# Convolutions, linear attention and a mixture of experts over image pairs

A Trainium2 kernel in raw Bass, and a series of changes to it. Each change is traced through the code, then its result is given.

The kernel takes the 16 images as 8 pairs, two images of 64 channels on 128 partitions, with 3136 pixels cut into seven chunks of 448. Each engine runs its own program: SP moves data between DRAM and on-chip memory, PE fills five PSUM areas `A` to `E`, ScalarE and DVE empty them, and Pool multiplies and splits operands. After a setup that lays out the weights, a loop over pairs runs the normalisation, the convolutions, the attention and the gate, storing `Y` to `t_keep` and the gate weights to `w_keep`; a final phase runs the experts and adds their output. Order between engines comes only from semaphores wrapped in `Signal`, whose thresholds are a setup count plus a fixed number of increments per pair. `room`, `filled` and `emptied` turn the list of uses of each PSUM area into such thresholds.

## The inputs

The reference program's inputs, by name, type and shape:

~~~text
x: float32 [16, 64, 56, 56]
L0_conv_w2: float32 [64, 64, 1, 3]
L0_conv_p6w: float32 [1, 64, 7, 1]
L0_conv_w7: float32 [64, 1, 1, 5]
L0_conv_w8: float32 [64, 1, 5, 5]
L0_conv_p9w: float32 [1, 1, 7, 64]
L1_attn_mask: bool [4, 2048]
L1_attn_wq_w: float32 [1024, 64]
L1_attn_wq_b: float32 [1024]
L1_attn_wk_w: float32 [1024, 64]
L1_attn_wk_b: float32 [1024]
L1_attn_wv_w: float32 [1024, 64]
L1_attn_wv_b: float32 [1024]
L1_attn_dense_w: float32 [64, 1024]
L1_attn_dense_b: float32 [64]
L1_ffn_gate_w: float32 [32, 64]
L1_ffn_gate_b: float32 [32]
L1_ffn_weight1: float32 [32, 65, 256]
L1_ffn_weight2: float32 [32, 257, 64]
~~~

## The kernel

This version passes the check below. Parts that the changes do not touch are left out, as marked.

~~~python
import concourse.bass as bass
from concourse import mybir
from contextlib import ExitStack
F32, F16, BF16 = mybir.dt.float32, mybir.dt.float16, mybir.dt.bfloat16
ALU = mybir.AluOpType
ACT = mybir.ActivationFunctionType
AX = mybir.AxisListType
P = 128
IMAGES, C, H, W = 16, 64, 56, 56
S = H * W
PAIRS = IMAGES // 2
HEADS = 16
FEAT = HEADS * C
NCHUNK = FEAT // P
ROWS = 8
PIX = ROWS * W
NPIX = S // PIX
TILES = (S + P - 1) // P
LAST = S - (TILES - 1) * P
GROUP = 8
GROUPS = [(g, min(GROUP, TILES - g)) for g in range(0, TILES, GROUP)]
SUB = PIX // 4
STEPS = 2 * NPIX
EXPERTS, HIDDEN = 32, 256
PADH, PITCH = H + 8, W + 6
GSIZE = 4 + PADH * PITCH + 8
PADH2, PADW2 = H + 6, W + 4
SPLIT = PITCH // 2
COLS = SPLIT + 6
HALFP = 2 * H
COLGROUPS = [(g, min(GROUP, COLS - g)) for g in range(0, COLS, GROUP)]
DROWS = C + HEADS
LN_EPS, GN_EPS, DEN_EPS = 1e-5, 1e-5, 1e-5
def tile_rows(t):
    return LAST if t == TILES - 1 else P
class Signal:
    def __init__(self, sem, per_pair, setup=0, unit=1):
        self.sem, self.per, self.setup, self.unit = sem, per_pair, setup, unit
    def first(self, n):
        return self.sem, n * self.unit
    def at(self, pair, n):
        return self.sem, pair * (self.per * self.unit) + (self.setup + n) * self.unit
    def after(self, n):
        return self.sem, (self.setup + PAIRS * self.per + n) * self.unit
def program(nc, x, w2, p6w, w7, w8, p9w, wq_w, wq_b, wk_w, wk_b, wv_w, wv_b, dense_w, dense_b,
            gate_w, gate_b, weight1, weight2, ident_c, avg_c, mask_c, cst_c, cs_c,
            out, t_keep, w_keep, o_keep):
    ctx = ExitStack()
    with ctx:
        ctx.enter_context(nc.allow_non_contiguous_dma(reason="small weights"))
        def sb(name, shape, dtype=F32):
            return ctx.enter_context(nc.sbuf_tensor(name, shape, dtype))
        def signal(name, per_pair=0, setup=0, unit=1):
            return Signal(ctx.enter_context(nc.semaphore(name)), per_pair, setup, unit)
        arena = sb("arena", [P, S + GSIZE + PADH2 * PADW2 + COLS * P])
        at0 = 0
        def carve(n):
            nonlocal at0
            at0 += n
            return arena[:, at0 - n:at0]
        X = carve(S)
        G = carve(GSIZE)
        def g_window(row, col, rows):
            at = 4 + row * PITCH + col
            return G[:, at:at + rows * PITCH].rearrange("p (h w) -> p h w", w=PITCH)[:, :, 0:W]
        T2 = carve(PADH2 * PADW2).rearrange("p (h w) -> p h w", w=PADW2)
        cols_flat = carve(COLS * P)
        UCOL = cols_flat.rearrange("p (j c) -> p j c", c=P)
        E = cols_flat[:, 0:2 * FEAT].rearrange("p (b f) -> p b f", b=2)
        KT = cols_flat[:, 2 * FEAT:4 * FEAT].rearrange("p (b f) -> p b f", b=2)
        EW = cols_flat[0:C, 0:S]
        Y = sb("Y", [P, S])
        R1 = sb("R1", [P, NCHUNK * PIX])
        R2 = sb("R2", [P, NCHUNK * PIX])
        YT = R1[:, 0:TILES * P].rearrange("p (t c) -> p t c", c=P)
        YG = R1[:, 0:TILES * P].rearrange("p (g c) -> p g c", c=C)
        SQ = R2[:, 0:TILES * P].rearrange("p (g c) -> p g c", c=C)
        UHL = R2[:, 0:TILES * P].bitcast(F16).rearrange("p (g s c) -> p g s c", s=2, c=C)
        Q = [r[:, :].rearrange("p (c n) -> p c n", n=PIX) for r in (R1, R2)]
        LG = R2[0:C, 0:S]
        plane = sb("plane", [P, S])
        UTS = [plane[:, i * S // 2:(i + 1) * S // 2].bitcast(F16) for i in range(2)]
        U2 = plane[:, :]
        small = sb("small", [P, 4 * FEAT + 2 * NCHUNK * DROWS])
        AT = [small[:, i * FEAT:(i + 1) * FEAT] for i in range(2)]
        MW = [small[:, (2 + i) * FEAT:(3 + i) * FEAT].rearrange("p (c o) -> p c o", o=P) for i in range(2)]
        KKF = [small[:, 4 * FEAT + i * NCHUNK * DROWS:4 * FEAT + (i + 1) * NCHUNK * DROWS] for i in range(2)]
        KK = [k.rearrange("p (c m) -> p c m", m=DROWS) for k in KKF]
        L2 = small[0:C, 0:S]
        WT = small[:, S + 32:S + 32 + TILES * C].rearrange("p (t e) -> p t e", e=C)
        EQ = sb("EQ", [P, 2, PIX])
        WKH, WKL, WQH, WQL = (sb(n, [P, FEAT], F16) for n in ("WKH", "WKL", "WQH", "WQL"))
        BD = sb("BD", [P, HEADS, P + 2])
# ... lines 94 to 98 left out
        SELB = sb("SELB", [P, 4, HEADS, C], BF16)
        CST = sb("CST", [P, S])
        CS = sb("CS", [P, TILES, 2])
        IDN = sb("IDN", [P, P])
        IDH = sb("IDH", [P, P], F16)
        AVG = sb("AVG", [P, P])
        SEL = sb("SEL", [P, 2, HEADS])
        FOLD = sb("FOLD", [P, C])
        GWT = sb("GWT", [P, C])
        UA = sb("UA", [P, 2, 2, C])
        DS = sb("DS", [DROWS, PIX])
        OS = sb("OS", [P, PIX])
        RR = sb("RR", [P, 2, SUB])
        RS3 = sb("RS3", [P, 3, SUB], BF16)
        PT = sb("PT", [C + 1, EXPERTS, IMAGES])
# ... lines 114 to 116 left out
        DBC = sb("DBC", [P, 1])
        GBC = sb("GBC", [C, 1])
        EPS = sb("EPS", [P, 1])
        NEG1 = sb("NEG1", [P, 1])
        BS = sb("BS", [P, NPIX, 6])
        MV = sb("MV", [P, 8])
        ST = sb("ST", [P, 4, 2 * TILES])
        MX = sb("MX", [C, 12])
        ps = {a: ctx.enter_context(nc.psum_tensor(f"ps_{a}", [P, 512 * (2 if a in "ABC" else 1)], F32))
              for a in "ABCDE"}
        turn = [0]
        def misc():
            turn[0] += 1
            return "ABC"[turn[0] % 3]
        setup_uses = [(k, misc()) for k in ("wk", "wq", "wd", "vd", "w2", "gw")]
        pair_uses = [("gmean", misc()), ("gvar", misc())]
        pair_uses += [(("t2", n), misc()) for n in range(NPIX)]
# ... lines 134 to 139 left out
            pair_uses += [(("kp", i, t), "AB"[t % 2]) for t in range(TILES)]
            pair_uses += [(("kv", 0, 0), "C")] if i == 0 else [(("kv", 1, 0), "D"), (("kv", 1, 1), "E")]
        pair_uses += [(("m", i, g), misc()) for i in range(2) for g in range(2)]
        for s in range(STEPS):
            pair_uses += [(("qp", s, cc), "AB"[cc % 2]) for cc in range(4)]
            pair_uses += [(("den", s), "E"), (("dsum", s), "C")]
            pair_uses += [(("rb", s, cc), "C") for cc in range(4)] + [(("out", s), "D"), (("fold", s), "C")]
        pair_uses += [(("yt2", g), misc()) for g in range(len(GROUPS))]
        pair_uses += [(("u2", g), misc()) for g in range(len(GROUPS))]
        pair_uses += [(("lg", n), misc()) for n in range(NPIX)]
        pair_uses += [(("wt", g), misc()) for g in range(2)] + [("pool", "D")]
        final_uses = [("hid", "A")] + [(("eo", g), "BC"[g % 2]) for g in range(2)]
        final_uses += [(("add", q, n), "ABC"[(q * NPIX + n) % 3]) for q in range(PAIRS) for n in range(NPIX)]
        order = {}
        totals = {}
        for phase, uses in (("setup", setup_uses), ("pair", pair_uses), ("final", final_uses)):
            count = dict.fromkeys("ABCDE", 0)
            for key, a in uses:
                count[a] += 1
                order[key] = (a, phase, count[a])
            totals[phase] = count
        filled_s = {a: signal(f"ps_{a}_filled", totals["pair"][a], totals["setup"][a]) for a in "ABCDE"}
        emptied_s = {a: signal(f"ps_{a}_emptied", totals["pair"][a], totals["setup"][a] + (a in "DE"))
                     for a in "ABCDE"}
        def value(signals, key, pair, less):
            a, phase, n = order[key]
            sig = signals[a]
            if phase == "setup":
                return sig.first(n - less)
            return sig.at(pair, n - less) if phase == "pair" else sig.after(n - less)
        def room(key, pair=None):
            return value(emptied_s, key, pair, 1)
        def filled(key, pair=None):
            return value(filled_s, key, pair, 0)
        def emptied(key, pair=None):
            return value(emptied_s, key, pair, 0)
        def last_uses(which, keys, pair=None):
            return list({order[k][0]: which(k, pair) for k in keys}.values())
        def products_done(k, pair):
            i, t = divmod(k, TILES)
            if t == TILES - 1:
                return filled(("kv", i, i), pair)
            return kv_used.at(pair, k + 1 - i)
        def passed(eng):
            eng.sem_inc(waits_passed.sem, 1)
        def area(key):
            return ps[order[key][0]]
        def fill(key):
            return filled_s[order[key][0]].sem, 1
        def empty(key):
            return emptied_s[order[key][0]].sem, 1
        loaded = signal("loaded", setup=1, unit=16 * 27)
        zeroed = signal("zeroed", setup=1)
        vstep = signal("vstep", per_pair=VSTEPS, setup=VSETUP)
        prepared = signal("prepared", setup=4)
        x_loaded = signal("x_loaded", 1, unit=16)
        stats = signal("stats", NPIX)
        gn_sums = signal("gn_sums", 1)
        g_ready = signal("g_ready", 1)
        centred1 = signal("centred1", 1, setup=1)
        centred2 = signal("centred2", 1)
        squared = signal("squared", 2)
        sums = signal("sums", 2)
        std = signal("std", 2)
        un_ready = signal("un_ready", 2)
        u_high = signal("u_high", 1)
        u_split = signal("u_split", 1)
        ua_ready = signal("ua_ready", 2 * TILES)
        e_ready = signal("e_ready", 2 * TILES)
        kv_used = signal("kv_used", 2 * (TILES - 1))
        eq_ready = signal("eq_ready", 4 * STEPS)
        gstep = signal("gstep", 3 * STEPS)
        split_ready = signal("split_ready", STEPS)
        t_stored = signal("t_stored", 1, setup=1, unit=16)
        lmax_ready = signal("lmax_ready", 1)
        l2_ready = signal("l2_ready", 1)
        exp_ready = signal("exp_ready", 2)
        w_ready = signal("w_ready", 1)
        w_stored = signal("w_stored", 1, unit=16)
        experts_loaded = signal("experts_loaded", unit=16 * 3)
        o_stored = signal("o_stored", unit=16)
        waits_passed = signal("waits_passed")
        ones_ready = signal("ones_ready")
        od_zeroed = signal("od_zeroed")
        od_loaded = signal("od_loaded", unit=32)
        last_t = [signal(f"last_t{b}", unit=16) for b in range(2)]
        last_w = [signal(f"last_w{b}", unit=16) for b in range(2)]
        last_out = [signal(f"last_out{b}", unit=16) for b in range(2)]
        x_v = x.rearrange("n c h w -> (n c) (h w)")
        out_v = out.rearrange("n c h w -> (n c) (h w)")
        WNAT = {n: v[:, 0:NCHUNK * P].rearrange("p (c s d) -> p c s d", s=2, d=C)
                for n, v in (("k", R1), ("q", R2), ("v", plane))}
        WB = {n: v[:, NCHUNK * P:NCHUNK * P + NCHUNK] for n, v in (("k", R1), ("q", R2), ("v", plane))}
        DN = Y[0:C, 0:FEAT]
        W2N = Y[:, FEAT:FEAT + 3 * C].rearrange("p (i k) -> p i k", k=3)
        W2B = Y[:, 1216:1216 + 3 * P].rearrange("p (k s i) -> p k s i", k=3, s=2)
        GWB = Y[0:C, 1600:1600 + P]
        P9N = Y[:, 1728:1728 + 7 * C].rearrange("p (k b) -> p k b", k=7)
        MASK = Y[:, 2176:2176 + P]
        WDT = Y[:, 2304:2304 + NCHUNK * C].rearrange("p (c o) -> p c o", o=C)
# ... lines 240 to 243 left out
        HID = R1[:, 0:2 * EXPERTS * IMAGES].rearrange("p (a e b) -> p a e b", a=2, b=IMAGES)
        EO = R2[0:IMAGES, 0:EXPERTS * C].rearrange("p (e o) -> p e o", o=C)
        ONES = R2[0:1, EXPERTS * C:EXPERTS * C + IMAGES]
        OD = small[0:C, 0:PAIRS * P].rearrange("p (q o) -> p q o", o=P)
        LT = [Y[:, :], arena[:, 0:S]]
        LW = [plane[0:C, :], CST[0:C, :]]
        block = ctx.enter_context(nc.Block())
        @block.sync
        def _(sp):
            loads = [(IDN[:], ident_c), (AVG[:], avg_c), (MASK, mask_c), (CST[:], cst_c), (CS[:], cs_c)]
            for n, w, b in (("k", wk_w, wk_b), ("q", wq_w, wq_b), ("v", wv_w, wv_b)):
                loads += [(WNAT[n][:, :, 0, :], w.rearrange("(c p) d -> p c d", p=P)),
                          (WB[n], b.rearrange("(c p) -> p c", p=P))]
            loads += [(DN, dense_w)]
            for i in range(2):
                half = slice(i * C, (i + 1) * C)
                loads += [(W2N[half], w2.rearrange("o i a k -> o i (a k)")),
                          (P6[half], p6w.rearrange("a c k b -> c (a k b)")),
                          (W8C[half], w8.rearrange("c a k l -> c (a k l)")),
                          (W7C[half], w7.rearrange("c a b k -> c (a b k)")),
                          (DBC[half], dense_b.rearrange("(c a) -> c a", a=1)),
                          (GBC[i * EXPERTS:(i + 1) * EXPERTS], gate_b.rearrange("(e a) -> e a", a=1))]
            loads += [(P9N, bass.AP(p9w.tensor, p9w.offset, [[0, P], [C, 7], [1, C]]))]
            sp.sem_inc(t_stored.sem, 16)
            for dst, src in loads:
                sp.dma_start(dst, src).then_inc(loaded.sem, 16)
            sp.wait_ge(*zeroed.first(1))
            for i in range(2):
                sp.dma_start(GWB[i * EXPERTS:(i + 1) * EXPERTS, i * C:(i + 1) * C],
                             gate_w).then_inc(loaded.sem, 16)
            assert len(loads) + 2 == loaded.unit // 16, len(loads)
            with sp.Fori(0, PAIRS) as pair:
                sp.wait_ge(*centred1.at(pair, 0))
                sp.dma_start(X, x_v[bass.ds(pair * P, P), :]).then_inc(x_loaded.sem, 16)
                sp.wait_ge(*emptied(("fold", STEPS - 1), pair))
                sp.dma_start(t_keep[bass.ds(pair * P, P), :], Y[:, :]).then_inc(t_stored.sem, 16)
                sp.wait_ge(*w_ready.at(pair, 1))
                sp.dma_start(w_keep[bass.ds(pair * C, C), :], EW).then_inc(w_stored.sem, 16)
            sp.wait_ge(*w_stored.after(0))
            sp.wait_ge(*emptied("pool", PAIRS - 1))
            sp.dma_start(W1S, weight1.rearrange("e d h -> d e h")).then_inc(experts_loaded.sem, 16)
            for a in range(2):
                sp.dma_start(W2S[:, a], weight2[:, a * P:(a + 1) * P, :].rearrange("e h o -> h e o"))\
                    .then_inc(experts_loaded.sem, 16)
            sp.dma_start(B2S, weight2[:, HIDDEN:HIDDEN + 1, :].rearrange("e a o -> a e o"))\
                .then_inc(o_stored.sem, 16)
# ... lines 290 to 298 left out
            for q in range(PAIRS):
# ... lines 300 to 304 left out
                else:
                    sp.wait_ge(*emptied("hid"))
                sp.wait_ge(*t_stored.after(0))
                sp.dma_start(LT[b], t_keep[q * P:(q + 1) * P, :]).then_inc(last_t[b].sem, 16)
                sp.dma_start(LW[b], w_keep[q * C:(q + 1) * C, :]).then_inc(last_w[b].sem, 16)
# ... lines 310 to 319 left out
        def _(pool):
            pool.memset(arena[:, :], 0.0)
            pool.memset(small[:, :], 0.0)
            pool.memset(BD[:, :, :], 0.0)
            pool.memset(W2B, 0.0)
            pool.memset(GWB, 0.0)
# ... lines 326 to 329 left out
            with pool.Fori(0, PAIRS) as pair:
                pool.wait_ge(*un_ready.at(pair, 1))
                for i in range(2):
                    for t in range(TILES):
                        k = i * TILES + t
                        if k >= 2:
                            pool.wait_ge(*products_done(k - 2, pair))
                        r = tile_rows(t)
                        pool.tensor_tensor(
                            out=UA[0:r, k % 2], op=ALU.mult,
                            in0=YG[0:r, 2 * t + i:2 * t + i + 1, :].broadcast_to([r, 2, C]),
                            in1=CS[0:r, t, :].unsqueeze(2).broadcast_to([r, 2, C]),
                        ).then_inc(ua_ready.sem, 1)
                for s in range(STEPS):
                    pool.wait_ge(*emptied(("dsum", s), pair))
                    if s >= 1:
                        pool.wait_ge(*filled(("rb", s - 1, 3), pair))
                    passed(pool)
                    pool.tensor_copy(RS3[:, 0], RR[:, 0]).then_inc(gstep.sem, 1)
                    pool.wait_ge(*gstep.at(pair, 3 * s + 1))
                    pool.tensor_tensor(out=RR[:, 1], in0=RR[:, 0], in1=RS3[:, 0], op=ALU.subtract)\
                        .then_inc(gstep.sem, 1)
                    pool.wait_ge(*gstep.at(pair, 3 * s + 2))
                    passed(pool)
                    pool.tensor_copy(RS3[:, 1], RR[:, 1]).then_inc(gstep.sem, 1)
                    pool.wait_ge(*gstep.at(pair, 3 * s + 3))
                    pool.tensor_tensor(out=RS3[:, 2], in0=RR[:, 1], in1=RS3[:, 1], op=ALU.subtract)\
                        .then_inc(split_ready.sem, 1)
            pool.wait_ge(*emptied("pool", PAIRS - 1))
            pool.memset(OD, 0.0).then_inc(od_zeroed.sem, 1)
        @block.scalar
        def _(act):
            act.wait_ge(*zeroed.first(1))
            act.wait_ge(*loaded.first(1))
            with act.Fori(0, PAIRS) as pair:
                act.wait_ge(*filled("gvar", pair))
                act.activation(MV[:, 6:7], area("gvar")[:, 0:1], ACT.Sqrt, bias=EPS[:, 0:1])\
                    .then_inc(*empty("gvar"))
                for n in range(NPIX):
                    act.wait_ge(*filled(("t2", n), pair))
                    act.activation(T2[:, 3 + n * ROWS:3 + (n + 1) * ROWS, 2:2 + W],
                                   area(("t2", n))[:, 0:PIX].rearrange("p (h w) -> p h w", w=W),
                                   ACT.Copy).then_inc(*empty(("t2", n)))
                for g, (j, m) in enumerate(COLGROUPS):
                    act.wait_ge(*filled(("ucol", g), pair))
                    act.activation(UCOL[0:HALFP, j:j + m, :],
                                   area(("ucol", g))[0:HALFP, 0:m * P].rearrange("p (j c) -> p j c", c=P),
                                   ACT.Copy).then_inc(*empty(("ucol", g)))
                def layer_norm(which, uses, centred):
                    for g, (t, m) in enumerate(GROUPS):
                        act.wait_ge(*filled((uses, g), pair))
                        r = P if m > 1 else LAST
                        act.activation(YT[0:r, t:t + m, :],
                                       area((uses, g))[0:r, 0:m * P].rearrange("p (t c) -> p t c", c=P),
                                       ACT.Copy).then_inc(*empty((uses, g)))
                    act.wait_ge(*centred.at(pair, 1))
                    act.activation(SQ, YG, ACT.Square).then_inc(squared.sem, 1)
                    act.wait_ge(*sums.at(pair, which))
                    act.activation(ST[:, 2, :], ST[:, 1, :], ACT.Sqrt, scale=1.0 / C, bias=EPS[:, 0:1])\
                        .then_inc(std.sem, 1)
                layer_norm(1, "yt", centred1)
                act.wait_ge(*un_ready.at(pair, 1))
                act.activation(UHL[:, :, 0, :], YG, ACT.Copy).then_inc(u_high.sem, 1)
# ... lines 393 to 432 left out
                act.wait_ge(*lmax_ready.at(pair, 1))
                act.activation(EW, LG, ACT.Exp, bias=MX[:, 8:9], accum_out=MX[:, 9:10])\
                    .then_inc(exp_ready.sem, 1)
                act.wait_ge(*l2_ready.at(pair, 1))
                act.activation(L2, L2, ACT.Exp, bias=MX[:, 8:9]).then_inc(exp_ready.sem, 1)
                for g in range(2):
                    act.wait_ge(*filled(("wt", g), pair))
                    m = 16 if g == 0 else TILES - 16
                    act.activation(WT[:, 16 * g:16 * g + m, :],
                                   area(("wt", g))[:, 0:m * C].rearrange("p (t e) -> p t e", e=C), ACT.Copy)\
                        .then_inc(*empty(("wt", g)))
            act.wait_ge(*filled("hid"))
            act.activation(HID, area("hid")[:, :].rearrange("p (a e b) -> p a e b", a=2, b=IMAGES), ACT.Gelu)\
                .then_inc(*empty("hid"))
        @block.vector
        def _(dve):
            links = [0]
            now = [vstep.first]
            def link(ins):
                links[0] += 1
                ins.then_inc(vstep.sem, 1)
                dve.wait_ge(*now[0](links[0]))
            for s in (centred1, emptied_s["D"], emptied_s["E"]):
                dve.sem_inc(s.sem, 1)
            dve.wait_ge(*zeroed.first(1))
            dve.wait_ge(*loaded.first(1))
            for n, one in (("k", 1.0), ("q", 1.0), ("v", 0.0)):
                w = WNAT[n]
                link(dve.tensor_copy(ST[:, 0, 0:NCHUNK], w[:, :, 0, C - 1]))
                link(dve.tensor_tensor(out=w[:, :, 0, :], in0=w[:, :, 0, :], op=ALU.subtract,
                                       in1=ST[:, 0, 0:NCHUNK].unsqueeze(2).broadcast_to([P, NCHUNK, C])))
                link(dve.tensor_scalar(w[:, :, 0, C - 1], WB[n], one, None, ALU.add))
                dve.tensor_copy(w[:, :, 1, :], w[:, :, 0, :]).then_inc(prepared.sem, 1)
            for k in range(3):
                for i in range(2):
                    half = slice(i * C, (i + 1) * C)
                    link(dve.tensor_copy(W2B[half, k, i, :], W2N[half, :, k]))
            dve.tensor_copy(IDH[:, :], IDN[:, :]).then_inc(prepared.sem, 1)
            for d, w, m in ((D8, W8C, 25), (D7, W7C, 5)):
                link(dve.tensor_tensor(out=d[:, :, :], op=ALU.mult,
                                       in0=IDN[:, :].unsqueeze(1).broadcast_to([P, m, P]),
                                       in1=w[:, :].unsqueeze(2).broadcast_to([P, m, P])))
            for k in range(7):
                link(dve.tensor_tensor(out=P9T[:, k, :].rearrange("p (s b) -> p s b", s=2), op=ALU.mult,
                                       in0=MASK.rearrange("p (s b) -> p s b", s=2),
                                       in1=P9N[:, k, :].unsqueeze(1).broadcast_to([P, 2, C])))
            for j in range(4):
                link(dve.tensor_copy(SELB[:, j], IDN[:, 32 * j:32 * j + HEADS].unsqueeze(2)
                                     .broadcast_to([P, HEADS, C])))
            for d in range(2):
                link(dve.tensor_tensor(out=SEL[:, d, :], in0=IDN[:, 0:HEADS], in1=IDN[:, C:C + HEADS],
                                       op=ALU.add))
            link(dve.tensor_tensor(out=FOLD[:, :], in0=IDN[:, 0:C], in1=IDN[:, C:P], op=ALU.add))
            link(dve.tensor_copy(BD[:, :, P], IDN[:, C - 1:C].broadcast_to([P, HEADS])))
            link(dve.tensor_copy(BD[:, :, P + 1], IDN[:, P - 1:P].broadcast_to([P, HEADS])))
            for n, hi, lo in (("wk", WKH, WKL), ("wq", WQH, WQL)):
                dve.wait_ge(*filled(n))
                link(dve.tensor_copy(hi[:, :], area(n)[:, :]))
                dve.tensor_tensor(out=lo[:, :], in0=area(n)[:, :], in1=hi[:, :], op=ALU.subtract)\
                    .then_inc(*empty(n))
            dve.wait_ge(*filled("wd"))
            dve.tensor_copy(WDT, area("wd")[:, 0:NCHUNK * C].rearrange("p (c o) -> p c o", o=C))\
                .then_inc(*empty("wd"))
            dve.wait_ge(*filled("vd"))
            for s in range(2):
                vd = area("vd")[:, s * 512:(s + 1) * 512].rearrange("p (h o) -> p h o", o=C)
                link(dve.tensor_copy(BD[0:C, s:HEADS:2, 0:C], vd[0:C]))
                ins = dve.tensor_copy(BD[C:P, s:HEADS:2, C:P], vd[C:P])
            ins.then_inc(*empty("vd"))
            dve.wait_ge(*filled("w2"))
            dve.tensor_copy(W2T[:, :, :], area("w2")[:, 0:3 * P].rearrange("p (k o) -> p k o", k=3))\
                .then_inc(*empty("w2"))
            dve.wait_ge(*filled("gw"))
            link(dve.tensor_copy(GWT[:, :], area("gw")[:, 0:C]))
            link(dve.memset(R1[:, :], 0.0))
            dve.memset(R2[:, :], 0.0).then_inc(*empty("gw"))
            assert links[0] == VSETUP, links[0]
            with dve.Fori(0, PAIRS) as pair:
                links[0] = 0
                now[0] = lambda n: vstep.at(pair, n)
                dve.wait_ge(*emptied_s[order["gw"][0]].first(order["gw"][2]))
                dve.wait_ge(*x_loaded.at(pair, 1))
                for n in range(NPIX):
                    dve.bn_stats(out=BS[:, n, :], in_=X[:, n * PIX:(n + 1) * PIX]).then_inc(stats.sem, 1)
                dve.wait_ge(*stats.at(pair, NPIX))
                passed(dve)
                dve.bn_aggr(out=MV[:, 0:2], in_=BS[:, :, :]).then_inc(gn_sums.sem, 1)
                dve.wait_ge(*filled("gmean", pair))
                link(dve.tensor_copy(MV[:, 2:3], area("gmean")[:, 0:1]))
                link(dve.tensor_tensor(out=MV[:, 3:4], in0=MV[:, 0:1], in1=MV[:, 2:3], op=ALU.subtract))
                link(dve.tensor_tensor(out=MV[:, 4:5], in0=MV[:, 3:4], in1=MV[:, 3:4], op=ALU.mult))
# ... lines 524 to 546 left out
                ins.then_inc(*empty("t3t"))
                dve.wait_ge(*t_stored.at(pair, 0))
                for n in range(NPIX):
                    dve.wait_ge(*filled(("conv", n), pair))
# ... lines 551 to 553 left out
                def layer_norm(which, uses, centred):
# ... lines 555 to 565 left out
                    return dve.tensor_tensor(out=YG, in0=YG, op=ALU.mult,
                                             in1=ST[:, 3, :].unsqueeze(2).broadcast_to(wide))
                link(layer_norm(1, "yt", centred1))
                dve.memset(YG[:, :, C - 1:C], 1.0).then_inc(un_ready.sem, 1)
                dve.wait_ge(*u_high.at(pair, 1))
# ... lines 571 to 595 left out
                def q_features(s, cc):
                    n, key = 4 * s + cc, ("qp", s, cc)
                    dve.wait_ge(*eq_ready.at(pair, n + 1))
                    if s >= 2 and cc == 0:
                        dve.wait_ge(*filled(("out", s - 2), pair))
                    dve.scalar_tensor_tensor(
                        out=Q[s % 2][:, 2 * cc:2 * cc + 2, :], in0=EQ[:, :, :], scalar=1.0,
                        in1=area(key)[:, :].rearrange("p (c n) -> p c n", c=2)[:, :, 0:PIX],
                        op0=ALU.min, op1=ALU.max).then_inc(*empty(key))
# ... lines 605 to 617 left out
                def scale(s, cc):
                    key = ("rb", s, cc)
                    q = Q[s % 2][:, 2 * cc:2 * cc + 2, :]
                    dve.wait_ge(*filled(key, pair))
                    dve.tensor_tensor(out=q, in0=q, op=ALU.mult,
                                      in1=area(key)[:, :].rearrange("p (c n) -> p c n", c=2)[:, :, 0:PIX])\
                        .then_inc(*empty(key))
                def residual(s):
                    i, n = divmod(s, NPIX)
                    cut, half = slice(n * PIX, (n + 1) * PIX), slice(i * C, (i + 1) * C)
                    dve.wait_ge(*filled(("out", s), pair))
                    if s >= 1:
                        dve.wait_ge(*filled(("fold", s - 1), pair))
                    dve.tensor_tensor(out=OS[:, :], in0=area(("out", s))[:, 0:PIX], in1=CST[:, cut],
                                      op=ALU.mult).then_inc(*empty(("out", s)))
                    dve.wait_ge(*filled(("fold", s), pair))
                    dve.scalar_tensor_tensor(out=Y[half, cut], in0=area(("fold", s))[half, 0:PIX],
                                             scalar=DBC[half, 0:1], in1=Y[half, cut], op0=ALU.add, op1=ALU.add)\
                        .then_inc(*empty(("fold", s)))
# ... lines 637 to 647 left out
                for w in last_uses(emptied, [("lg", n) for n in range(NPIX)], pair):
                    dve.wait_ge(*w)
                passed(dve)
                link(dve.max(out=MX[:, 0:8], in_=LG))
                dve.tensor_scalar(MX[:, 8:9], MX[:, 0:1], -1.0, None, ALU.mult).then_inc(lmax_ready.sem, 1)
# ... lines 653 to 682 left out
        def _(pe):
# ... lines 684 to 694 left out
            pe.wait_ge(*prepared.first(4))
            pe.wait_ge(*emptied_s[order["wd"][0]].first(order["wd"][2]))
            pe.wait_ge(*room("vd"))
            for h in range(HEADS):
                c, half = h // 2, slice(h % 2 * C, (h % 2 + 1) * C)
                at = h % 2 * 512 + c * C
                ins = pe.matmul(area("vd")[:, at:at + C],
                                WNAT["v"][half, c].rearrange("p s d -> p (s d)"), WDT[half, c, :],
                                start=True, stop=True)
            ins.then_inc(*fill("vd"))
            pe.wait_ge(*room("w2"))
            for k in range(3):
# ... lines 707 to 710 left out
            pe.transpose(area("gw")[:, 0:C], GWB, IDN[0:C, 0:C]).then_inc(*fill("gw"))
            pe.wait_ge(*emptied_s[order["gw"][0]].first(order["gw"][2]))
            with pe.Fori(0, PAIRS) as pair:
                for m, key in enumerate(("gmean", "gvar")):
# ... lines 715 to 765 left out
                def to_tokens(uses):
                    for g, (t, m) in enumerate(GROUPS):
                        key = (uses, g)
                        pe.wait_ge(*room(key, pair))
                        passed(pe)
                        for a in range(m):
                            r = tile_rows(t + a)
                            at = (t + a) * P
                            ins = pe.transpose(area(key)[0:r, a * P:(a + 1) * P], Y[:, at:at + r], IDN[:, :])
                        ins.then_inc(*fill(key))
# ... lines 776 to 779 left out
                for i in range(2):
                    for g, (t, m) in enumerate(GROUPS):
                        key = ("uts", i, g)
                        pe.wait_ge(*room(key, pair))
                        passed(pe)
                        half = area(key)[:, 0:512].bitcast(F16)
                        for a in range(m):
# ... lines 787 to 791 left out
                def k_project(i, t):
                    key, r = ("kp", i, t), tile_rows(t)
                    pe.wait_ge(*room(key, pair))
                    for n in range(2):
                        cut = slice(n * 512, (n + 1) * 512)
                        for m, w in enumerate((WKH, WKL)):
                            ins = pe.matmul(area(key)[0:r, cut], UTS[i][:, t * P:t * P + r], w[:, cut],
                                            start=m == 0, stop=m == 1)
                    ins.then_inc(*fill(key))
# ... lines 801 to 825 left out
                for i in range(2):
                    for b in range(1 + i):
                        pe.wait_ge(*emptied(("kv", i, b), pair))
                    for g in range(2):
                        key = ("m", i, g)
                        pe.wait_ge(*room(key, pair))
                        for h in range(8 * g, 8 * g + 8):
                            c = h // 2 % 4
                            half = slice(h % 2 * C, (h % 2 + 1) * C)
                            ins = pe.matmul(area(key)[half, c * 256:c * 256 + P + 2],
                                            AT[i][:, h * C:(h + 1) * C], BD[:, h, :], start=True, stop=True)
                        ins.then_inc(*fill(key))
                def q_project(s, cc):
                    i, n = divmod(s, NPIX)
                    key = ("qp", s, cc)
                    pe.wait_ge(*room(key, pair))
                    for a in range(2):
                        c = 2 * cc + a
                        for m, w in enumerate((WQH, WQL)):
                            ins = pe.matmul(area(key)[:, a * 512:a * 512 + PIX], w[:, c * P:(c + 1) * P],
                                            UTS[i][:, n * PIX:(n + 1) * PIX], start=m == 0, stop=m == 1)
                    ins.then_inc(*fill(key))
# ... lines 848 to 860 left out
                def q_sums(s):
                    key = ("dsum", s)
                    pe.wait_ge(*emptied(("den", s), pair))
                    pe.wait_ge(*room(key, pair))
                    for j in range(4):
                        ins = pe.matmul(area(key)[32 * j:32 * j + 32, 0:SUB],
                                        SEL[0:DROWS, :, :].rearrange("p d h -> p (d h)"),
                                        DS[:, j * SUB:(j + 1) * SUB], start=True, stop=True)
                    ins.then_inc(*fill(key))
# ... lines 870 to 884 left out
                def q_output(s, cc):
                    i = s // NPIX
                    key = ("out", s)
                    if cc == 0:
                        pe.wait_ge(*room(key, pair))
                    pe.wait_ge(*emptied(("rb", s, cc), pair))
                    for c in (2 * cc, 2 * cc + 1):
                        ins = pe.matmul(area(key)[:, 0:PIX], MW[i][:, c, :], Q[s % 2][:, c, :],
                                        start=c == 0, stop=c == NCHUNK - 1)
                    if cc == 3:
                        ins.then_inc(*fill(key))
                def q_fold(s):
                    i = s // NPIX
                    key = ("fold", s)
                    pe.wait_ge(*emptied(("out", s), pair))
                    pe.wait_ge(*room(key, pair))
                    pe.matmul(area(key)[i * C:(i + 1) * C, 0:PIX], FOLD[:, :], OS[:, :],
                              start=True, stop=True).then_inc(*fill(key))
# ... lines 903 to 919 left out
                for g, (t, m) in enumerate(GROUPS):
                    key = ("u2", g)
                    pe.wait_ge(*room(key, pair))
                    passed(pe)
                    for a in range(m):
                        r = tile_rows(t + a)
# ... lines 926 to 935 left out
                for g in range(2):
                    key = ("wt", g)
                    pe.wait_ge(*room(key, pair))
                    passed(pe)
                    for t in range(16 * g, min(16 * g + 16, TILES)):
                        r = tile_rows(t)
# ... lines 942 to 959 left out
                                    PT[:, e, :], start=True, stop=True)
            ins.then_inc(*fill("hid"))
            pe.wait_ge(*emptied("hid"))
            pe.wait_ge(*ones_ready.after(1))
            pe.wait_ge(*o_stored.after(1))
            for g in range(2):
                key = ("eo", g)
                pe.wait_ge(*room(key))
                for e in range(16 * g, 16 * g + 16):
                    dst = area(key)[0:IMAGES, e % 16 * C:(e % 16 + 1) * C]
                    for a in range(2):
                        pe.matmul(dst, HID[:, a, e, :], W2S[:, a, e, :], start=a == 0, stop=False)
                    ins = pe.matmul(dst, ONES, B2S[:, e, :], start=False, stop=True)
                ins.then_inc(*fill(key))
            pe.wait_ge(*od_loaded.after(1))
            for q in range(PAIRS):
                pe.wait_ge(*last_w[q % 2].after(q // 2 + 1))
                for n in range(NPIX):
                    key = ("add", q, n)
                    pe.wait_ge(*room(key))
                    pe.matmul(area(key)[:, 0:PIX], OD[:, q, :], LW[q % 2][:, n * PIX:(n + 1) * PIX],
                              start=True, stop=True).then_inc(*fill(key))
VSETUP = 39
VSTEPS = 35
LOW = -3.0e38
_INS = ["x", "L0_conv_w2", "L0_conv_p6w", "L0_conv_w7", "L0_conv_w8", "L0_conv_p9w", "L1_attn_wq_w",
        "L1_attn_wq_b", "L1_attn_wk_w", "L1_attn_wk_b", "L1_attn_wv_w", "L1_attn_wv_b", "L1_attn_dense_w",
        "L1_attn_dense_b", "L1_ffn_gate_w", "L1_ffn_gate_b", "L1_ffn_weight1", "L1_ffn_weight2"]
def shape_constants():
    import numpy as np
    ident = np.eye(P, dtype=np.float32)
    channel = np.arange(P)
    avg = np.where(channel[:, None] // 2 == channel[None, :] // 2, 0.5, 0.0).astype(np.float32)
    mask = np.where(channel[:, None] // C == channel[None, :] // C,
                    -1.0 / (np.sqrt(S) * np.sqrt(7 * C)), 0.0).astype(np.float32)
    pos = (np.float32(1.57) * np.arange(S, dtype=np.float32) / np.float32(S)).astype(np.float32)
    cos, sin = np.cos(pos).astype(np.float32), np.sin(pos).astype(np.float32)
    cst = np.concatenate([np.tile(cos, (C, 1)), np.tile(sin, (C, 1))]).astype(np.float32)
    padded = np.zeros((2, TILES * P), np.float32)
    padded[0, :S], padded[1, :S] = cos, sin
    cs = np.ascontiguousarray(padded.reshape(2, TILES, P).transpose(2, 1, 0))
    return {"ident": ident, "avg": avg, "mask": mask, "cst": cst, "cs": cs}
def kernel(**inputs):
    import numpy as np
    import concourse.bacc as bacc
# ... lines 1005 to 1011 left out
    for name, a in arrays.items():
        args.append(nc.dram_tensor(name, a.shape, mybir.dt.from_np(a.dtype), kind="ExternalInput").ap())
    args.append(nc.dram_tensor("out", (IMAGES, C, H, W), F32, kind="ExternalOutput").ap())
    args.append(nc.dram_tensor("t_keep", (IMAGES * C, S), F32, kind="Internal").ap())
    args.append(nc.dram_tensor("w_keep", (IMAGES * EXPERTS, S), F32, kind="Internal").ap())
    args.append(nc.dram_tensor("o_keep", (IMAGES, EXPERTS, C), F32, kind="Internal").ap())
# ... lines 1018 to 1021 left out
~~~

## The check

Each version is built for the chip and then run in the instruction-level simulator with its race detector on. The run must end, and the outputs must be finite and agree with the reference within bounds. A version can fail by a data race (a PSUM bank conflict among them), a semaphore race, a deadlock, NaN or inf, wrong values, a read of memory that it has not written, or a refusal by the build. The simulator fills memory that was never written with NaN and refuses most reads of bytes that still belong to an earlier tile.

## Change 1, to the kernel above

~~~diff
--- before.py
+++ after.py
@@ -350,7 +350,6 @@
                     pool.tensor_tensor(out=RR[:, 1], in0=RR[:, 0], in1=RS3[:, 0], op=ALU.subtract)\
                         .then_inc(gstep.sem, 1)
                     pool.wait_ge(*gstep.at(pair, 3 * s + 2))
-                    passed(pool)
                     pool.tensor_copy(RS3[:, 1], RR[:, 1]).then_inc(gstep.sem, 1)
                     pool.wait_ge(*gstep.at(pair, 3 * s + 3))
                     pool.tensor_tensor(out=RS3[:, 2], in0=RR[:, 1], in1=RS3[:, 1], op=ALU.subtract)\
@@ -452,8 +451,6 @@
                 links[0] += 1
                 ins.then_inc(vstep.sem, 1)
                 dve.wait_ge(*now[0](links[0]))
-            for s in (centred1, emptied_s["D"], emptied_s["E"]):
-                dve.sem_inc(s.sem, 1)
             dve.wait_ge(*zeroed.first(1))
             dve.wait_ge(*loaded.first(1))
             for n, one in (("k", 1.0), ("q", 1.0), ("v", 0.0)):
~~~

The change removes DVE's opening increments of `centred1`, `emptied_s["D"]` and `emptied_s["E"]`, leaving their `setup` counts in place, and removes one `passed(pool)`. Two things are to be checked: whether every first-pair wait on `centred1` and on the `D` and `E` areas can be reached by the remaining increments, and whether `pool.tensor_copy(RS3[:, 1], RR[:, 1])` starts only after the subtraction into `RR[:, 1]` has completed.

`centred1` keeps `setup=1`, so SP's first wait in the pair loop, `centred1.at(pair, 0)`, asks for 1 in pair 0. The removed `dve.sem_inc` loop brought that 1. The increment that remains belongs to DVE's `layer_norm(1, "yt", centred1)`, which stands in the loop body behind `dve.wait_ge(*x_loaded.at(pair, 1))`. That wait asks for 16, which the load of `X` brings, and SP issues this load only after its `centred1` wait. SP stands at `centred1` 0 of 1; DVE stands ahead of its first `bn_stats` at `x_loaded` 0 of 16. Neither can move.

`totals["setup"][a] + (a in "DE")` is a second fault: the first `room` on `D` and on `E` asks for 1 with 0 there. Setup uses take only `A`, `B` and `C` through `misc()`, so DVE finishes setup and meets `x_loaded` first.

On Pool, `passed(pool)` adds to `waits_passed`, not to `gstep`. The wait for `3 * s + 2`, which the completed subtraction raises, still stands directly ahead of the copy, so that order holds.

Verdict: it deadlocks.

Result: the version deadlocked.

~~~text
DeadlockException: Deadlock detected!
simulate(): machine quiescent with 15 timeline(s) still parked — deadlock:
  Core 0: DVE waits for SP, SP waits for DVE.
  The program has branches, so an instruction said to be still to come may never run.
  Core 0: DVE is stuck at I-1575 (BNStats, kernel.py:513): x_loaded (Sem114) is 0 and must be >= 16. SP I-95
~~~

## Change 2, to the kernel above

~~~diff
--- before.py
+++ after.py
@@ -159,8 +159,7 @@
                 order[key] = (a, phase, count[a])
             totals[phase] = count
         filled_s = {a: signal(f"ps_{a}_filled", totals["pair"][a], totals["setup"][a]) for a in "ABCDE"}
-        emptied_s = {a: signal(f"ps_{a}_emptied", totals["pair"][a], totals["setup"][a] + (a in "DE"))
-                     for a in "ABCDE"}
+        emptied_s = {a: signal(f"ps_{a}_emptied", totals["pair"][a], totals["setup"][a]) for a in "ABCDE"}
         def value(signals, key, pair, less):
             a, phase, n = order[key]
             sig = signals[a]
@@ -196,7 +195,7 @@
         stats = signal("stats", NPIX)
         gn_sums = signal("gn_sums", 1)
         g_ready = signal("g_ready", 1)
-        centred1 = signal("centred1", 1, setup=1)
+        centred1 = signal("centred1", 1)
         centred2 = signal("centred2", 1)
         squared = signal("squared", 2)
         sums = signal("sums", 2)
@@ -210,7 +209,7 @@
         eq_ready = signal("eq_ready", 4 * STEPS)
         gstep = signal("gstep", 3 * STEPS)
         split_ready = signal("split_ready", STEPS)
-        t_stored = signal("t_stored", 1, setup=1, unit=16)
+        t_stored = signal("t_stored", 1, unit=16)
         lmax_ready = signal("lmax_ready", 1)
         l2_ready = signal("l2_ready", 1)
         exp_ready = signal("exp_ready", 2)
@@ -264,7 +263,6 @@
                           (DBC[half], dense_b.rearrange("(c a) -> c a", a=1)),
                           (GBC[i * EXPERTS:(i + 1) * EXPERTS], gate_b.rearrange("(e a) -> e a", a=1))]
             loads += [(P9N, bass.AP(p9w.tensor, p9w.offset, [[0, P], [C, 7], [1, C]]))]
-            sp.sem_inc(t_stored.sem, 16)
             for dst, src in loads:
                 sp.dma_start(dst, src).then_inc(loaded.sem, 16)
             sp.wait_ge(*zeroed.first(1))
@@ -350,7 +348,6 @@
                     pool.tensor_tensor(out=RR[:, 1], in0=RR[:, 0], in1=RS3[:, 0], op=ALU.subtract)\
                         .then_inc(gstep.sem, 1)
                     pool.wait_ge(*gstep.at(pair, 3 * s + 2))
-                    passed(pool)
                     pool.tensor_copy(RS3[:, 1], RR[:, 1]).then_inc(gstep.sem, 1)
                     pool.wait_ge(*gstep.at(pair, 3 * s + 3))
                     pool.tensor_tensor(out=RS3[:, 2], in0=RR[:, 1], in1=RS3[:, 1], op=ALU.subtract)\
@@ -452,8 +449,6 @@
                 links[0] += 1
                 ins.then_inc(vstep.sem, 1)
                 dve.wait_ge(*now[0](links[0]))
-            for s in (centred1, emptied_s["D"], emptied_s["E"]):
-                dve.sem_inc(s.sem, 1)
             dve.wait_ge(*zeroed.first(1))
             dve.wait_ge(*loaded.first(1))
             for n, one in (("k", 1.0), ("q", 1.0), ("v", 0.0)):
~~~

The change removes the opening increments of `t_stored`, `centred1`, `emptied_s["D"]` and `emptied_s["E"]` together with their `setup` counts, and removes one `passed(pool)`. Two things are to be checked: whether every wait on these four semaphores stands for the same event as before in every pair and after the loop, and whether first-pair waits whose value becomes zero guard nothing that needs ordering.

`at(pair, 0)` is now `pair` for `centred1` and 16 * `pair` for `t_stored`. Each threshold and each running count fell by the same one unit, so SP's load of `X` in pair p still follows p centrings, and DVE's wait still follows p stores. `t_stored.after(0)` is 128, the sum of eight stores of 16. Setup uses go only to `A`, `B` and `C`, so `totals["setup"]` is 0 for `D` and `E`, and the nth use of either in the first pair asks for n - 1 emptyings.

In pair 0 the first waits on all four ask for 0. The removed DVE increments stood ahead of DVE's first wait, and SP's stood ahead of its first load, so the former unit certified no finished work and its loss removes no order. `D` and `E` have no setup user whose contents could still be needed.

`passed(pool)` raised only `waits_passed`. The wait for `gstep.at(pair, 3 * s + 2)`, raised by the subtraction into `RR[:, 1]`, still precedes the copy.

Verdict: it passes the check.

Result: the version passed the check.

## Change 3, on top of change 2

~~~diff
--- before.py
+++ after.py
@@ -263,6 +263,7 @@
                           (DBC[half], dense_b.rearrange("(c a) -> c a", a=1)),
                           (GBC[i * EXPERTS:(i + 1) * EXPERTS], gate_b.rearrange("(e a) -> e a", a=1))]
             loads += [(P9N, bass.AP(p9w.tensor, p9w.offset, [[0, P], [C, 7], [1, C]]))]
+            sp.sem_inc(t_stored.sem, 16)
             for dst, src in loads:
                 sp.dma_start(dst, src).then_inc(loaded.sem, 16)
             sp.wait_ge(*zeroed.first(1))
@@ -348,6 +349,7 @@
                     pool.tensor_tensor(out=RR[:, 1], in0=RR[:, 0], in1=RS3[:, 0], op=ALU.subtract)\
                         .then_inc(gstep.sem, 1)
                     pool.wait_ge(*gstep.at(pair, 3 * s + 2))
+                    passed(pool)
                     pool.tensor_copy(RS3[:, 1], RR[:, 1]).then_inc(gstep.sem, 1)
                     pool.wait_ge(*gstep.at(pair, 3 * s + 3))
                     pool.tensor_tensor(out=RS3[:, 2], in0=RR[:, 1], in1=RS3[:, 1], op=ALU.subtract)\
~~~

The change puts back `sp.sem_inc(t_stored.sem, 16)` ahead of the loads, with `t_stored` still declared without `setup`, and puts back one `passed(pool)`. Two things are to be checked: whether `t_stored.at(pair, 0)` holds DVE's writes to `Y` until the previous pair's store has read it, and whether `t_stored.after(0)` holds the loads into `LT` until the last store to `t_keep` has landed.

`t_stored.at(pair, 0)` is 16 * `pair`, and `sp.sem_inc` supplies 16 before any store. In pair p the wait thus asks for p - 1 stores and leaves out the store of pair p - 1. Another wait covers it. SP issues that store of `Y` first and the load of `X` for pair p later; both span 128 partitions, so both use all 16 engines. The Trainium skill (DMA: Bandwidth & Descriptors) states that within one queue of one engine, a later descriptor's completion means that an earlier one has finished reading. DVE passes `x_loaded.at(pair, 1)` before any write of pair p, so `Y` has been read.

`t_stored.after(0)` is 128, which the opening 16 and seven stores make. SP passes `w_stored.after(0)` earlier: 128 with no head start, hence all eight stores to `w_keep`. Each follows its pair's store to `t_keep`, and its 64 rows also use 16 engines. The same page states that an engine's increment lands only after all its earlier writes, so `t_keep` is complete before `LT` is loaded.

Verdict: it passes the check.

Result: the version passed the check.

## Change 4, on top of change 3

~~~diff
--- before.py
+++ after.py
@@ -263,7 +263,6 @@
                           (DBC[half], dense_b.rearrange("(c a) -> c a", a=1)),
                           (GBC[i * EXPERTS:(i + 1) * EXPERTS], gate_b.rearrange("(e a) -> e a", a=1))]
             loads += [(P9N, bass.AP(p9w.tensor, p9w.offset, [[0, P], [C, 7], [1, C]]))]
-            sp.sem_inc(t_stored.sem, 16)
             for dst, src in loads:
                 sp.dma_start(dst, src).then_inc(loaded.sem, 16)
             sp.wait_ge(*zeroed.first(1))
~~~

The change removes `sp.sem_inc(t_stored.sem, 16)` ahead of the loads, with `t_stored` declared without `setup`. Two things are to be checked: whether `t_stored.at(pair, 0)` lets the first pair proceed and holds each later pair's writes to `Y` until the previous store has completed, and whether `t_stored.after(0)` equals the total that the stores to `t_keep` alone bring.

`t_stored` has `setup` 0 and `unit=16`, so `t_stored.at(pair, 0)` is 16 * `pair`, and every count now comes from a store of `Y`. In pair 0 the wait asks for 0 and DVE proceeds. `Y` also held setup weights, but DVE enters the pair only after `filled("gw")`, raised by PE's last setup transpose; the Trainium skill (TensorE: Matmul & The Clock Gate) states that matmuls complete in program order, so PE's reads of that staging are over.

In pair p, SP issues the store only after `emptied(("fold", STEPS - 1), pair)`, which needs DVE's `residual` of step 13, past the `t_stored` wait. At most p stores have therefore been issued when DVE waits, and 16 * p needs all 16 increments of each. A half-finished store cannot satisfy it.

`t_stored.after(0)` is (0 + 8 * 1) * 16 = 128. Eight stores to `t_keep` bring 8 * 16 = 128. The wait is reachable and asks for the full count of every store, so no load into `LT` starts before the last one has landed.

Verdict: it passes the check.

Result: the version passed the check.

## Change 5, on top of change 2

~~~diff
--- before.py
+++ after.py
@@ -209,7 +209,7 @@
         eq_ready = signal("eq_ready", 4 * STEPS)
         gstep = signal("gstep", 3 * STEPS)
         split_ready = signal("split_ready", STEPS)
-        t_stored = signal("t_stored", 1, unit=16)
+        t_stored = signal("t_stored", 1, setup=1, unit=16)
         lmax_ready = signal("lmax_ready", 1)
         l2_ready = signal("l2_ready", 1)
         exp_ready = signal("exp_ready", 2)
@@ -348,6 +348,7 @@
                     pool.tensor_tensor(out=RR[:, 1], in0=RR[:, 0], in1=RS3[:, 0], op=ALU.subtract)\
                         .then_inc(gstep.sem, 1)
                     pool.wait_ge(*gstep.at(pair, 3 * s + 2))
+                    passed(pool)
                     pool.tensor_copy(RS3[:, 1], RR[:, 1]).then_inc(gstep.sem, 1)
                     pool.wait_ge(*gstep.at(pair, 3 * s + 3))
                     pool.tensor_tensor(out=RS3[:, 2], in0=RR[:, 1], in1=RS3[:, 1], op=ALU.subtract)\
~~~

The change declares `t_stored` with `setup=1` again, adds no increment of that semaphore, and puts back one `passed(pool)`. Two things are to be checked: whether DVE's first-pair wait on `t_stored.at(pair, 0)` can be met by an increment that does not itself depend on DVE passing it, and whether the stores to `t_keep` can bring the semaphore to `t_stored.after(0)`.

`t_stored` has `setup=1` and `unit=16`, so `t_stored.at(pair, 0)` asks for 16 in pair 0, and the semaphore starts at 0. The increment comes from SP's store of `Y` to `t_keep`. SP issues that store after `sp.wait_ge(*emptied(("fold", STEPS - 1), pair))`, and the emptying of step 13's fold is the `.then_inc(*empty(("fold", s)))` in DVE's `residual`. `residual` is defined further down the same loop body, behind `dve.wait_ge(*t_stored.at(pair, 0))`.

The circle closes: DVE waits for `t_stored` at 0 of 16, the store that would raise it waits in SP for DVE's last `fold` emptying, and DVE cannot reach that emptying. Pool joins them at `un_ready.at(pair, 1)`, which DVE raises only after its layer norm, also behind the stuck wait.

`t_stored.after(0)` is (1 + 8) * 16 = 144, while eight stores bring 8 * 16 = 128. That wait is out of reach as well. It stands after SP's pair loop, and pair 0 never ends, so the first-pair wait is met first.

Verdict: it deadlocks.

Result: the version deadlocked.

~~~text
DeadlockException: Deadlock detected!
simulate(): machine quiescent with 43 timeline(s) still parked — deadlock:
  core 0 I-1672: parked on SemWait { wait: SyncWait { sync_type: semaphore, id: 132, ant_name: Some("t_stored"), wait_mode: sem_ge_reg, wait_value: None, wait_reg: Some("DVE_tmp_1583") }, receive_overhead_ns: 11 }
  core 0 I-229: parked on SemWait { wait: SyncWait { sync_type: semaphore, id: 123, ant_name: Some("un_ready"), wait_mode: sem_ge_reg, wait_value: None, wait_reg: Some("Pool_tmp_226") }, receive_overhead_ns: 35 }
  core 0 I-230: parked on DeviceAcquire { device: Engine { engine: Pool, component: WAIT_STAGE }, role: OTHER, parts: DeviceParts { mask: 65535, mode: 0 } }
  core 0 I-3466: parked on DeviceAcquire { device: Engine { engine: PE, component: WAIT_STAGE }, role: OTHER, parts: DeviceParts { mask: 65535, mode: 0 } }
[cut]
~~~

## Change 6, on top of change 2

~~~diff
--- before.py
+++ after.py
@@ -195,7 +195,7 @@
         stats = signal("stats", NPIX)
         gn_sums = signal("gn_sums", 1)
         g_ready = signal("g_ready", 1)
-        centred1 = signal("centred1", 1)
+        centred1 = signal("centred1", 1, setup=1)
         centred2 = signal("centred2", 1)
         squared = signal("squared", 2)
         sums = signal("sums", 2)
@@ -348,6 +348,7 @@
                     pool.tensor_tensor(out=RR[:, 1], in0=RR[:, 0], in1=RS3[:, 0], op=ALU.subtract)\
                         .then_inc(gstep.sem, 1)
                     pool.wait_ge(*gstep.at(pair, 3 * s + 2))
+                    passed(pool)
                     pool.tensor_copy(RS3[:, 1], RR[:, 1]).then_inc(gstep.sem, 1)
                     pool.wait_ge(*gstep.at(pair, 3 * s + 3))
                     pool.tensor_tensor(out=RS3[:, 2], in0=RR[:, 1], in1=RS3[:, 1], op=ALU.subtract)\
~~~

The change declares `centred1` with `setup=1` again, adds no increment of that semaphore, and puts back one `passed(pool)`. Two things are to be checked: whether SP's first-pair wait on `centred1.at(pair, 0)` can be met before the load of `X` that DVE awaits through `x_loaded`, and whether ScalarE's wait on `centred1.at(pair, 1)` matches the increments made by that point in each pair.

With `setup=1`, `centred1.at(pair, 0)` is `pair` + 1, so SP's first wait of pair 0 asks for 1. The semaphore starts at 0, and its per-pair increment belongs to DVE's `layer_norm(1, "yt", centred1)`. Ahead of that call, DVE's loop body has `dve.wait_ge(*x_loaded.at(pair, 1))`, which asks for 16 in pair 0. Those 16 come from `sp.dma_start(X, ...)`, the line directly behind SP's `centred1` wait. SP needs DVE's centring, the centring needs the loaded `X`, and the load needs SP to pass. DVE halts at `x_loaded` 0 of 16, before its first `bn_stats`.

ScalarE's `centred.at(pair, 1)` becomes `pair` + 2 for `centred1`. One centring per pair has brought only `pair` + 1 by that point, so this wait is one short in every pair. It is a second fault, but ScalarE first waits in the loop body for `filled("gvar", pair)`, a group statistic of the `X` that is never loaded. The circle between SP and DVE is met first, and pair 0 never ends.

Verdict: it deadlocks.

Result: the version deadlocked.

~~~text
DeadlockException: Deadlock detected!
simulate(): machine quiescent with 15 timeline(s) still parked — deadlock:
  Core 0: DVE waits for SP, SP waits for DVE.
  The program has branches, so an instruction said to be still to come may never run.
  Core 0: DVE is stuck at I-1588 (BNStats, kernel.py:512): x_loaded (Sem114) is 0 and must be >= 16. SP I-94
~~~

## Change 7, on top of change 2

~~~diff
--- before.py
+++ after.py
@@ -489,11 +489,9 @@
             dve.tensor_copy(WDT, area("wd")[:, 0:NCHUNK * C].rearrange("p (c o) -> p c o", o=C))\
                 .then_inc(*empty("wd"))
             dve.wait_ge(*filled("vd"))
-            for s in range(2):
-                vd = area("vd")[:, s * 512:(s + 1) * 512].rearrange("p (h o) -> p h o", o=C)
-                link(dve.tensor_copy(BD[0:C, s:HEADS:2, 0:C], vd[0:C]))
-                ins = dve.tensor_copy(BD[C:P, s:HEADS:2, C:P], vd[C:P])
-            ins.then_inc(*empty("vd"))
+            vd = area("vd")[:, :].rearrange("p (h o) -> p h o", o=C)
+            link(dve.tensor_copy(BD[0:C, :, 0:C], vd[0:C]))
+            dve.tensor_copy(BD[C:P, :, C:P], vd[C:P]).then_inc(*empty("vd"))
             dve.wait_ge(*filled("w2"))
             dve.tensor_copy(W2T[:, :, :], area("w2")[:, 0:3 * P].rearrange("p (k o) -> p k o", k=3))\
                 .then_inc(*empty("w2"))
@@ -974,7 +972,7 @@
                     pe.wait_ge(*room(key))
                     pe.matmul(area(key)[:, 0:PIX], OD[:, q, :], LW[q % 2][:, n * PIX:(n + 1) * PIX],
                               start=True, stop=True).then_inc(*fill(key))
-VSETUP = 39
+VSETUP = 38
 VSTEPS = 35
 LOW = -3.0e38
 _INS = ["x", "L0_conv_w2", "L0_conv_p6w", "L0_conv_w7", "L0_conv_w8", "L0_conv_p9w", "L1_attn_wq_w",
~~~

The change replaces the two-pass copy from `area("vd")` into `BD` by one copy per partition half over all heads, and lowers `VSETUP` to 38. Two things are to be checked: whether the 64-column blocks of `area("vd")`, as the `vd` matmuls place them, lie in the head order that `BD` needs, and whether `VSETUP` equals the number of `link` calls made in setup.

The `vd` matmuls write head h at `at = h % 2 * 512 + c * C` with `c = h // 2`. In blocks of 64 columns that is block 8 * (h % 2) + h // 2: the even heads 0, 2, ..., 14 fill blocks 0 to 7 and the odd heads fill blocks 8 to 15. The removed loop undid this with `s:HEADS:2`. The new view `p (h o) -> p h o` takes block b as head b, so `BD[:, 1]` receives head 2, `BD[:, 2]` head 4 and `BD[:, 8]` head 1. Only heads 0 and 15 land in their own slot.

The `m` matmuls pair `AT[i][:, h * C:(h + 1) * C]` with `BD[:, h, :]`. For 14 of 16 heads, one head's sums are thus multiplied by another head's value and output weights, and the sum over heads that reaches `Y` and `out` is wrong.

The old loop made two `link` calls and the new code makes one, so setup makes 39 - 1 = 38. `VSETUP` is 38: the assertion and the `vstep` thresholds hold, so the run ends with wrong numbers.

Verdict: it gives wrong values.

Result: the version gave wrong values.

~~~text
output 0 (16, 64, 56, 56): relative error 2.051e-01 (under 2e-2 is asked for); farthest at (3, 24, 4, 44): -44.148136138916016 for -23.50921058654785
~~~
